# A change to a kernel

A Trainium2 kernel in raw Bass. Each change is traced through the code before it is run; then its result is given, and at the end why.

## The inputs

The reference program's inputs, by name, type and shape:

~~~text
x: float32 [2, 256, 128]
ctx_1024: float32 [2, 512, 128]
L0_attn_w_qkv: float32 [16, 3, 128, 64]
L0_attn_w_o: float32 [1024, 128]
L0_xattn_sim_alpha: float32 [1]
L0_xattn_sim_beta: float32 [1]
L0_ffn_W1: float32 [8, 128, 512]
L0_ffn_b1: float32 [8, 512]
L0_ffn_W2: float32 [8, 512, 128]
L0_ffn_b2: float32 [8, 128]
L0_ffn_Wr: float32 [128, 8]
L0_ffn_br: float32 [8]
~~~

## The kernel

This version passes the check below. Parts that the changes do not touch are left out, as marked.

~~~python
from contextlib import ExitStack
import concourse.bass as bass
from concourse import mybir
F32 = mybir.dt.float32
F32R = mybir.dt.float32r
U32 = mybir.dt.uint32
ALU = mybir.AluOpType
ACT = mybir.ActivationFunctionType
AX_X = mybir.AxisListType.X
P = 128
EPS = 1e-5
def decoder_layer(nc, x, ctx, w_qkv, w_o, sim_alpha, sim_beta, W1, b1, W2, b2, Wr, br, out):
    B, S, D = x.shape
    H, _, _, N = w_qkv.shape
    K = ctx.shape[1]
    E, _, HID = W1.shape
    T = B * S
    TT = T // P
    QT = S // P
    KT = K // P
    PAIRS = H // 2
    STEPS = B * PAIRS
    UNITS = 2 * STEPS
    HC = HID // P
    CH = E * HC
    NE = B * E
    BIASED = 1
    NQK, NP, NPT, NHID, NW, NS = 3, 4, 4, 8, 4, 3
    SCALE = float(N) ** -0.5
    assert D == P and N == 64 and S == 256 and B == 2 and K == 512 and HID == 512 and HC == 4
    with ExitStack() as stack:
        def sb(name, shape, dt=F32):
            return stack.enter_context(nc.sbuf_tensor(name, shape, dt))
        def sem(name):
            return stack.enter_context(nc.semaphore(name))
        ident = sb("ident", [P, P])
# ... lines 37 to 39 left out
        xr = sb("xr", [P, TT, D])
        ctx_sb = sb("ctx_sb", [P, B * KT, D])
        ctxT = sb("ctxT", [P, B, K])
        wqkv = sb("wqkv", [P, 3, H * N])
        wo = sb("wo", [P, PAIRS, D])
        ab = sb("ab", [P, 2])
        nab = sb("nab", [P, 4])
# ... lines 47 to 58 left out
        rstd = sb("rstd", [P, 3, TT])
        xn = sb("xn", [P, TT, D])
        xaT = sb("xaT", [P, T])
        xnT = sb("xnT", [P, T])
        xThi = sb("xThi", [P, T], F32R)
# ... lines 64 to 97 left out
        wgtT = sb("wgtT", [E, T])
        hid = sb("hid", [P, NHID, 2, S])
        bank = [stack.enter_context(nc.psum_tensor(f"bank{n}", [P, 512], F32)) for n in range(8)]
        bank_scores, bank_turned = bank[0:3], bank[3:5]
        bank_proj, bank_o, bank_m = bank[5:8]
        bank_hidden = [bank[2], bank[0], bank[1], bank[3]]
        bank_expert = [bank_proj, bank_o]
        ONE_TURNED = 20
        bank_x = bank_turned[1]
        bank_cross = [bank_m, bank_x]
        def proj_bank(s):
            return bank_turned[1] if s == 1 else bank_proj
        def turned(u):
            return bank_turned[u % 2 if u < ONE_TURNED else 0]
        def norm_bank(m):
            return bank_x if NORMS[m][0] == 2 else bank_m
        ld_ctx, ld_wo, ld_ab, ld_small, ld_b1 = (sem(n) for n in ("ld_ctx", "ld_wo", "ld_ab", "ld_small", "ld_b1"))
        ld_x = [sem(f"ld_x{b}") for b in range(B)]
        ld_w = [sem(f"ld_w{n}") for n in range(8)]
        ld_w1 = [sem(f"ld_w1_{n}") for n in range(E)]
        ld_w2 = [sem(f"ld_w2_{n}") for n in range(E)]
        stored = sem("stored")
        identity_ready = sem("identity_ready")
        zeroed = sem("zeroed")
# ... lines 122 to 131 left out
        xT_psum = sem("xT_psum")
        xaT_ready = sem("xaT_ready")
        ctxT_psum = sem("ctxT_psum")
        ctxT_ready = sem("ctxT_ready")
        b1T_psum = sem("b1T_psum")
        b1_ready = sem("b1_ready")
        x2nT_ready = sem("x2nT_ready")
        x3nT_ready = sem("x3nT_ready")
        x3_split = sem("x3_split")
        v_psum = sem("v_psum")
        v_ready = sem("v_ready")
        proj_psum = sem("proj_psum")
        qk_ready = sem("qk_ready")
        scores_ready = sem("scores_ready")
        max_ready = sem("max_ready")
        exp_ready = sem("exp_ready")
        rden_ready = sem("rden_ready")
        probs_ready = sem("probs_ready")
        pT_psum = sem("pT_psum")
        pT_ready = sem("pT_ready")
# ... lines 152 to 166 left out
        xout_psum = sem("xout_psum")
        x2_ready = sem("x2_ready")
        logit_psum = sem("logit_psum")
        shift_ready = sem("shift_ready")
# ... lines 171 to 177 left out
        h_ready = sem("h_ready")
        eo_psum = sem("eo_psum")
        summed = sem("summed")
        x_t = x.rearrange("b (t p) d -> p (b t) d", p=P)
        out_t = out.rearrange("b (t p) d -> p (b t) d", p=P)
        HALF = H * N // 2
        QUART = HALF // 2
        WPIECES = [(0, 0, QUART), (1, 0, QUART), (2, 0, HALF), (0, QUART, QUART), (1, QUART, QUART),
                   (2, HALF, HALF), (0, HALF, HALF), (1, HALF, HALF)]
        QPIECES = [n for n, piece in enumerate(WPIECES) if piece[0] == 0]
        VPIECES = [(0, 0), (1, 0), (0, 1), (1, 1), (2, 0), (3, 0), (2, 1), (3, 1)]
        NORMS = [(0, 0), (0, 1), (1, 0), (2, 0), (1, 1), (2, 1)]
        block = stack.enter_context(nc.Block())
        @block.sync
        def _(sp):
            def piece(n):
                a, first, count = WPIECES[n]
                sp.dma_start(wqkv[:, a, first:first + count].rearrange("p (h n) -> p h n", n=N),
                             w_qkv[first // N:(first + count) // N, a].rearrange("h d n -> d h n")).then_inc(ld_w[n], 16)
            def first_layer(e):
                if e >= NW:
                    sp.wait_ge(elo_ready, e - NW + 1)
                sp.dma_start(w1raw[:, e % NW], W1[e]).then_inc(ld_w1[e], 16)
            sp.dma_start(xr[:, 0:QT], x_t[:, 0:QT]).then_inc(ld_x[0], 16)
            for n in range(len(WPIECES)):
                piece(n)
            first_layer(0)
            sp.dma_start(ctx_sb[:, :, :], ctx.rearrange("b (c p) d -> p (b c) d", p=P)).then_inc(ld_ctx, 16)
            for e in range(1, NW):
                first_layer(e)
            sp.dma_start(b1r[:, :], b1.rearrange("e (c p) -> (e c) p", p=P)).then_inc(ld_b1, 16)
            sp.dma_start(wo[:, :, :], w_o.rearrange("(c p) d -> p c d", p=P)).then_inc(ld_wo, 16)
            sp.dma_start(ab[:, 0:1], sim_alpha.partition_broadcast(P)).then_inc(ld_ab, 16)
            sp.dma_start(ab[:, 1:2], sim_beta.partition_broadcast(P)).then_inc(ld_ab, 16)
            sp.dma_start(b2s[:, :], b2).then_inc(ld_small, 16)
            sp.dma_start(wr[:, :], Wr).then_inc(ld_small, 16)
            sp.dma_start(brb[:, :], br.partition_broadcast(P)).then_inc(ld_small, 16)
            for e in range(NW, E):
                first_layer(e)
            for e in range(E):
                sp.dma_start(w2[:, e], W2[e].rearrange("(c p) d -> p c d", p=P)).then_inc(ld_w2[e], 16)
            for t in range(TT):
                sp.wait_ge(summed, QT * (E * (t // QT + 1) - 1) + t % QT + 1)
                sp.dma_start(out_t[:, t], xr[:, t]).then_inc(stored, 16)
            sp.wait_ge(stored, 16 * TT)
        @block.gpsimd
        def _(pool):
            def scale_queries(m):
                n = QPIECES[m]
                _, first, count = WPIECES[n]
                pool.wait_ge(ld_w[n], 16)
                nc.gpsimd.tensor_scalar(wqkv[:, 0, first:first + count], wqkv[:, 0, first:first + count], SCALE, 1.0,
                                        ALU.mult, ALU.mult).then_inc(wq_scaled, 1)
            def split_hi(e):
                pool.wait_ge(ld_w1[e], 16)
                nc.gpsimd.tensor_copy(w1hi[:, e], w1raw[:, e % NW]).then_inc(ehi_ready, 1)
            def split_lo(e):
                pool.wait_ge(ehi_ready, e + 1)
                nc.gpsimd.tensor_tensor(w1lo[:, e], w1raw[:, e % NW], w1hi[:, e].bitcast(F32), ALU.subtract)\
                    .then_inc(elo_ready, 1)
            def root(m):
                n, b = NORMS[m]
                pool.wait_ge(var_ready, m + 1)
                nc.gpsimd.tensor_tensor(rstd[:, n, b * QT:(b + 1) * QT], vare[:, n, b * QT:(b + 1) * QT],
                                        half[:, :], ALU.pow).then_inc(rstd_ready, 1)
            def normalise(u):
                pool.wait_ge(rden_ready, u + 1)
                for t in range(QT):
                    last = nc.gpsimd.tensor_scalar(probs[:, u % NP, t], probs[:, u % NP, t], rden[:, u, t:t + 1], 1.0,
                                                   ALU.mult, ALU.mult)
                last.then_inc(probs_ready, 1)
            def offset_exponential(t):
                pool.wait_ge(expn_ready, t + 1)
                nc.gpsimd.tensor_scalar(expn[:, t % QT], expn[:, t % QT], -1.0, -1.0, ALU.mult, ALU.add)\
                    .then_inc(offset_ready, 1)
            def sigmoid(q):
                b, c2 = q // 2, q % 2
                pool.wait_ge(tanh_ready, q + 1)
                half_rows = thT[:, 2 * c2:2 * c2 + 2].rearrange("p c s -> p (c s)")
                nc.gpsimd.tensor_scalar(half_rows, half_rows, 0.5, 0.5, ALU.mult, ALU.add).then_inc(sim_ready, 1)
            def one_hot(t):
                pool.wait_ge(index_ready, t + 1)
                if t >= QT:
                    pool.wait_ge(agg_psum, 2)
                if t == 0:
                    pool.wait_ge(iota_ready, 1)
                nc.gpsimd.tensor_scalar(mask[:, t % QT], iota_k[:, :], idxf[:, t:t + 1], None, ALU.is_equal)\
                    .then_inc(mask_ready, 1)
            nc.gpsimd.memset(ident[:, :], 0.0).then_inc(zeroed, 1)
            nc.gpsimd.memset(half[:, :], -0.5).then_inc(const_ready, 1)
            nc.gpsimd.memset(ones[:, :], 1.0).then_inc(const_ready, 1)
            pool.wait_ge(zeroed, 1)
            nc.gpsimd.affine_select(out=ident[:, :], in_=ident[:, :], compare_op=ALU.not_equal, fill=1.0,
                                    base=0, pattern=[[-1, P]], channel_multiplier=1).then_inc(identity_ready, 1)
            pool.wait_ge(const_ready, 2)
# ... lines 273 to 276 left out
            nc.gpsimd.iota(iota_k[:, :], [[1, K]], base=0, channel_multiplier=0,
                           allow_small_or_imprecise_dtypes=True).then_inc(iota_ready, 1)
            scale_queries(2)
            for i in range(STEPS):
# ... lines 281 to 308 left out
        @block.scalar
        def _(act):
            act.dma_start(xr[:, QT:TT], x_t[:, QT:TT]).then_inc(ld_x[1], 16)
            def copy_xaT(b):
                act.wait_ge(xT_psum, b + 1)
                nc.scalar.activation(xaT[:, b * S:(b + 1) * S], bank_m[:, 0:S], ACT.Copy).then_inc(xaT_ready, 1)
            def copy_v(n):
                act.wait_ge(v_psum, n + 1)
                t, h2 = VPIECES[n]
                nc.scalar.activation(v[:, t, h2 * HALF:(h2 + 1) * HALF], bank_m[:, 0:HALF], ACT.Copy).then_inc(v_ready, 1)
            def exponentials(u):
                act.wait_ge(max_ready, u + 1)
                if u >= NP:
                    act.wait_ge(pT_psum, u - NP + 1)
                for t in range(QT):
                    last = nc.scalar.activation(probs[:, u % NP, t], bank_scores[u % NS][:, t * S:(t + 1) * S], ACT.Exp,
                                                bias=nmax[:, u, t:t + 1], accum_out=den[:, u, t:t + 1])
                last.then_inc(exp_ready, 1)
            def copy_turned(u):
                act.wait_ge(pT_psum, u + 1)
                if u >= NPT:
                    act.wait_ge(av_done, (u - NPT) // 2 + 1)
                nc.scalar.activation(probsT[:, u % NPT].rearrange("p c s -> p (c s)"), turned(u)[:, :],
                                     ACT.Copy).then_inc(pT_ready, 1)
            def copy_x2nT(b):
                act.wait_ge(xT_psum, (3, 5)[b])
                nc.scalar.activation(xnT[:, b * S:(b + 1) * S], bank_m[:, 0:S], ACT.Copy).then_inc(x2nT_ready, 1)
            def sim_exponential(t):
                act.wait_ge(const_ready, 3)
                act.wait_ge(sim_psum, t + 1)
                if t >= QT:
                    act.wait_ge(mask_ready, t - QT + 1)
                nc.scalar.activation(expn[:, t % QT], bank_cross[t % QT][:, :], ACT.Exp, scale=nab[:, 0:1],
                                     bias=nab[:, 1:2]).then_inc(expn_ready, 1)
            def simT_tanh(q):
                b, c2 = q // 2, q % 2
                act.wait_ge(simT_psum, q + 1)
                if b:
                    act.wait_ge(xout_psum, b)
                nc.scalar.activation(thT[:, 2 * c2:2 * c2 + 2].rearrange("p c s -> p (c s)"), bank_cross[c2][:, :], ACT.Tanh,
                                     scale=nab[:, 2:3], bias=nab[:, 3:4]).then_inc(tanh_ready, 1)
            def copy_x3nT(b):
                act.wait_ge(xT_psum, (4, 6)[b])
                nc.scalar.activation(xnT[:, b * S:(b + 1) * S], bank_x[:, 0:S], ACT.Copy).then_inc(x3nT_ready, 1)
            def router_tanh(b):
                act.wait_ge(shift_ready, b + 1)
                nc.scalar.activation(lth[:, b * QT:(b + 1) * QT], lsh[:, b * QT:(b + 1) * QT], ACT.Tanh, scale=0.5)\
                    .then_inc(lth_ready, 1)
            def gelu(p):
                if p == 0:
                    act.wait_ge(b1_ready, 1)
                act.wait_ge(h_psum, p + 1)
                if p >= NHID:
                    act.wait_ge(eo_psum, (p - NHID) // 2 + 1)
                for i in range(2):
                    c = 2 * (p % (2 * E)) + i
                    last = nc.scalar.activation(hid[:, p % NHID, i], bank_hidden[p % 4][:, i * S:(i + 1) * S], ACT.Gelu,
                                                bias=b1s[:, c:c + 1])
                last.then_inc(h_ready, 1)
            copy_xaT(0)
            for i in range(STEPS + 1):
                if i == 11:
                    copy_x2nT(0)
                if i == 12:
                    simT_tanh(0)
                if i < STEPS:
                    exponentials(2 * i)
                if i == 0:
                    copy_v(0)
                if i == 1:
                    copy_xaT(1)
                    copy_v(1)
                if i == 11:
                    sim_exponential(0)
                    sim_exponential(1)
                if i == 12:
                    simT_tanh(1)
                if i >= 1:
                    copy_turned(2 * i - 2)
                if i == 16:
# ... lines 389 to 393 left out
                if i == 15:
                    copy_x3nT(0)
            for n in range(NE):
                if n == 2:
                    copy_x2nT(1)
                if n == 3:
                    sim_exponential(2)
                    sim_exponential(3)
                gelu(2 * n)
                if n == 7:
                    router_tanh(1)
                gelu(2 * n + 1)
                if n == 3:
                    simT_tanh(2)
                    simT_tanh(3)
                if n == 6:
                    copy_x3nT(1)
        @block.tensor
        def _(pe):
            def turn_tiles(m, src):
                b = NORMS[m][1]
                if m == 1:
                    pe.wait_ge(v_ready, 1)
                if NORMS[m][0] == 2:
                    pe.wait_ge(outk_ready, 2 * b + 2)
                for g in range(QT):
                    pe.wait_ge(norm_ready, m * QT + g + 1)
                    last = nc.tensor.transpose(norm_bank(m)[:, g * P:(g + 1) * P], src[:, b * QT + g], ident[:, :])
                last.then_inc(xT_psum, 1)
            def project_v(n):
                t, h2 = VPIECES[n]
                pe.wait_ge(xaT_ready, 1 if n == 0 else 2)
                if h2 == 0:
                    pe.wait_ge(ld_w[2], 16)
                else:
                    pe.wait_ge(ld_w[5], 16)
                if n >= 1:
                    pe.wait_ge(v_ready, n)
                if n == 6:
                    pe.wait_ge(ctxT_ready, 1)
                if n == 7:
                    pe.wait_ge(ctxT_ready, 2)
                nc.tensor.matmul(bank_m[:, 0:HALF], xaT[:, t * P:(t + 1) * P], wqkv[:, 2, h2 * HALF:(h2 + 1) * HALF],
                                 start=True, stop=True).then_inc(v_psum, 1)
            def project(s):
                b, j = s // PAIRS, s % PAIRS
                pe.wait_ge(xaT_ready, b + 1)
                if j < PAIRS // 4:
                    pe.wait_ge(wq_scaled, 1)
                    pe.wait_ge(ld_w[1], 16)
                elif j < PAIRS // 2:
                    pe.wait_ge(wq_scaled, 2)
                    pe.wait_ge(ld_w[4], 16)
                else:
                    pe.wait_ge(wq_scaled, 3)
                    pe.wait_ge(ld_w[7], 16)
                if s >= 2:
                    pe.wait_ge(qk_ready, s)
                for a in range(2):
                    last = nc.tensor.matmul(proj_bank(s)[:, a * S:(a + 1) * S], wqkv[:, a, j * P:(j + 1) * P],
                                            xaT[:, b * S:(b + 1) * S], start=True, stop=True)
                last.then_inc(proj_psum, 1)
            def scores(s):
                pe.wait_ge(qk_ready, s + 1)
                if s >= 1:
                    pe.wait_ge(exp_ready, 2 * s - 1)
                for t in range(QT):
                    for hh in range(2):
                        u, r = 2 * s + hh, slice(hh * N, (hh + 1) * N)
                        last = nc.tensor.matmul(bank_scores[u % NS][:, t * S:(t + 1) * S], qk[r, s % NQK, t * P:(t + 1) * P],
                                                qk[r, s % NQK, S:2 * S], start=True, stop=True)
                        if t == QT - 1:
                            last.then_inc(scores_ready, 1)
            def turn(u):
                pe.wait_ge(probs_ready, u + 1)
                if u == 1:
                    pe.wait_ge(qk_ready, 2)
                if u > ONE_TURNED:
                    pe.wait_ge(pT_ready, u)
                elif u >= 2:
                    pe.wait_ge(pT_ready, u - 1)
                for c in range(QT):
                    for t in range(QT):
                        last = nc.tensor.transpose(turned(u)[:, c * S + t * P:c * S + (t + 1) * P],
                                                   probs[:, u % NP, t, c * P:(c + 1) * P], ident[:, :])
                last.then_inc(pT_psum, 1)
            def attend(s):
                b, j = s // PAIRS, s % PAIRS
                pe.wait_ge(pT_ready, 2 * s + 2)
                pe.wait_ge(v_ready, 4 * b + (2 if j < PAIRS // 2 else 4))
                if s >= 1:
                    pe.wait_ge(oT_ready, s)
                for c in range(QT):
                    for hh in range(2):
                        h = 2 * j + hh
                        last = nc.tensor.matmul(bank_o[hh * N:(hh + 1) * N, 0:S], v[:, b * QT + c, h * N:(h + 1) * N],
                                                probsT[:, (2 * s + hh) % NPT, c], start=(c == 0), stop=(c == QT - 1))
                last.then_inc(av_done, 1)
            def project_out(b, first, count):
                if first == 0:
                    if b == 0:
                        pe.wait_ge(b1_ready, 1)
                        pe.wait_ge(ld_wo, 16)
                    else:
                        pe.wait_ge(x2_ready, b)
                for j in range(first, first + count):
                    s = b * PAIRS + j
                    pe.wait_ge(oT_ready, s + 1)
                    for g in range(QT):
                        last = nc.tensor.matmul(bank_m[:, g * P:(g + 1) * P], oT[:, s, g * P:(g + 1) * P], wo[:, j],
                                                start=(j == 0 and g == 0), stop=(j == PAIRS - 1), skip_group_check=True)
                if first + count == PAIRS:
                    last.then_inc(out_done, 1)
            def turn_context(b):
                pe.wait_ge(ld_ctx, 16)
                pe.wait_ge(v_ready, 6 + b)
                for c in range(KT):
                    last = nc.tensor.transpose(bank_m[:, c * P:(c + 1) * P], ctx_sb[:, b * KT + c], ident[:, :])
                last.then_inc(ctxT_psum, 1)
            def turn_b1():
                pe.wait_ge(ld_b1, 16)
                pe.wait_ge(v_ready, 8)
                nc.tensor.transpose(bank_m[:, 0:CH], b1r[:, :], ident[0:CH, 0:CH]).then_inc(b1T_psum, 1)
            def similarity(t):
                pe.wait_ge(x2nT_ready, t // QT + 1)
                if t == 1:
                    pe.wait_ge(pT_ready, ONE_TURNED)
                if t == TT - 1:
                    pe.wait_ge(bias_ready, 1)
                nc.tensor.matmul(bank_cross[t % QT][:, :], xnT[:, t * P:(t + 1) * P], ctxT[:, t // QT], start=True, stop=True)\
                    .then_inc(sim_psum, 1)
            def similarity_turned(q):
                b, c2 = q // 2, q % 2
                pe.wait_ge(expn_ready, q + 1)
                for i in range(2):
                    c = 2 * c2 + i
                    last = nc.tensor.matmul(bank_cross[c2][:, i * S:(i + 1) * S], ctxT[:, b, c * P:(c + 1) * P],
                                            xnT[:, b * S:(b + 1) * S], start=True, stop=True)
                last.then_inc(simT_psum, 1)
            def aggregate(b):
                pe.wait_ge(xm_ready, QT * (b + 1))
                pe.wait_ge(mask_ready, QT * (b + 1))
                for c in range(KT):
# ... lines 537 to 539 left out
                    for g in range(QT):
                        m = mask[:, g, c * P:(c + 1) * P]
                        nc.tensor.matmul(bank_cross[c2][:, at:at + D + 2], m, xmhi[:, g], start=(g == 0), stop=False)
                        last = nc.tensor.matmul(bank_cross[c2][:, at:at + D], m, xmlo[:, g], start=False, stop=(g == QT - 1))
                    if i == 1:
                        last.then_inc(agg_psum, 1)
            def cross_out(b):
                for c in range(KT):
                    pe.wait_ge(outk_ready, 2 * b + c // 2 + 1)
                    pe.wait_ge(sim_ready, 2 * b + c // 2 + 1)
                    for g in range(QT):
                        last = nc.tensor.matmul(bank_m[:, g * P:(g + 1) * P], thT[:, c, g * P:(g + 1) * P], outk[:, c],
                                                start=(c == 0 and g == 0), stop=(c == KT - 1), skip_group_check=True)
                last.then_inc(xout_psum, 1)
            def logits(b):
                pe.wait_ge(x3nT_ready, b + 1)
                pe.wait_ge(ld_small, 48)
                for g in range(QT):
                    t = b * QT + g
                    last = nc.tensor.matmul(bank_x[:, g * E:(g + 1) * E], xnT[:, t * P:(t + 1) * P], wr[:, :],
                                            start=True, stop=True)
                last.then_inc(logit_psum, 1)
            def turn_weights(b):
                pe.wait_ge(wgt_ready, b + 1)
                for g in range(QT):
                    last = nc.tensor.transpose(bank_x[0:E, g * P:(g + 1) * P], wgt[:, b * QT + g], ident[:, :])
                last.then_inc(wgtT_psum, 1)
            def biases(b):
                pe.wait_ge(wgtT_ready, b + 1)
                for g in range(QT):
                    t = b * QT + g
                    last = nc.tensor.matmul(bank_x[:, g * P:(g + 1) * P], wgtT[:, t * P:(t + 1) * P], b2s[:, :],
                                            start=True, stop=True)
                last.then_inc(bias_psum, 1)
            def hidden(p):
# ... lines 575 to 577 left out
                if p < 3:
                    pe.wait_ge(exp_ready, UNITS - 2 + p)
                elif p == 3:
                    pe.wait_ge(pT_ready, UNITS)
                else:
                    pe.wait_ge(h_ready, p - 3)
                if b == 0:
                    pe.wait_ge(elo_ready, e + 1)
                tok = slice(b * S, (b + 1) * S)
                for i in range(2):
                    cols = slice((p % 2 * 2 + i) * P, (p % 2 * 2 + i + 1) * P)
                    dst = bank_hidden[p % 4][:, i * S:(i + 1) * S]
                    nc.tensor.matmul(dst, w1hi[:, e, cols], xThi[:, tok], start=True, stop=False)
                    nc.tensor.matmul(dst, w1hi[:, e, cols], xTlo[:, tok], start=False, stop=False)
                    last = nc.tensor.matmul(dst, w1lo[:, e, cols], xThi[:, tok], start=False, stop=True)
                last.then_inc(h_psum, 1)
            def expert_out(n):
                b, e = n // E, n % E
                pe.wait_ge(h_ready, 2 * n + 2)
                if b == 0:
                    pe.wait_ge(ld_w2[e], 16)
                if n == 0:
                    pe.wait_ge(qk_ready, STEPS)
                elif n == 1:
                    pe.wait_ge(oT_ready, STEPS)
                else:
                    pe.wait_ge(summed, QT * (n - 1))
                for g in range(QT):
                    for c in range(HC):
                        last = nc.tensor.matmul(bank_expert[n % 2][:, g * P:(g + 1) * P],
                                                hid[:, (2 * n + c // 2) % NHID, c % 2, g * P:(g + 1) * P], w2[:, e, c],
                                                start=(c == 0), stop=(c == HC - 1))
                last.then_inc(eo_psum, 1)
            pe.wait_ge(identity_ready, 1)
            turn_tiles(0, xn)
            project(0)
            project(1)
            for i in range(STEPS):
                scores(i)
                if i == 14:
                    aggregate(0)
                if i >= 2:
                    attend(i - 2)
                if i == 11:
                    similarity(0)
                    similarity(1)
                if i == 12:
                    similarity_turned(1)
                if i >= 1:
                    turn(2 * i - 2)
                if i == 0:
                    project_v(0)
                    turn_tiles(1, xn)
                if 1 <= i < 8:
                    project_v(i)
                if i == 8:
                    project_out(0, 0, 3)
                if i + 2 < STEPS:
                    project(i + 2)
                if i == 9:
                    project_out(0, 7, 1)
                if i >= 1:
                    turn(2 * i - 1)
                if i == 5:
                    turn_context(0)
                if i == 6:
                    turn_context(1)
                if i == 7:
                    turn_b1()
                if i == 8:
                    project_out(0, 3, 4)
                if i == 10:
                    turn_tiles(2, xn)
                if i == 11:
                    similarity_turned(0)
                if i == 14:
                    cross_out(0)
                if i == 15:
                    turn_tiles(3, xn)
            project_out(1, 0, 6)
            attend(STEPS - 2)
            logits(0)
            turn(UNITS - 2)
            hidden(0)
            turn(UNITS - 1)
            hidden(1)
            project_out(1, 6, 1)
            attend(STEPS - 1)
            hidden(2)
            project_out(1, 7, 1)
            hidden(3)
            for n in range(NE):
                if n == 0:
                    turn_weights(0)
# ... lines 672 to 675 left out
                expert_out(n)
                if n + 2 < NE:
                    hidden(2 * n + 4)
                if n == 0:
                    turn_tiles(4, xn)
                if n == 4:
                    cross_out(1)
                if n == 5:
                    turn_tiles(5, xn)
                if n + 2 < NE:
                    hidden(2 * n + 5)
                if n == 2:
# ... lines 688 to 698 left out
        def _(dve):
            steps = [0]
            step_of = {}
            def done(ins):
                steps[0] += 1
                ins.then_inc(step_done, 1)
                return steps[0]
            def after(step):
                dve.wait_ge(step_done, step)
            def layernorm_stats(m, src):
                n, b = NORMS[m]
                for t in range(b * QT, (b + 1) * QT):
                    s = done(nc.vector.bn_stats(stats[:, n, t], src[:, t]))
                after(s)
                for t in range(b * QT, (b + 1) * QT):
                    s = done(nc.vector.bn_aggr(mv[:, n, t], stats[:, n, t]))
                after(s)
                nc.vector.tensor_scalar(vare[:, n, b * QT:(b + 1) * QT], mv[:, n, b * QT:(b + 1) * QT, 1], EPS, None,
                                        ALU.add).then_inc(var_ready, 1)
            def layernorm_apply(m, src, dst):
                n, b = NORMS[m]
                dve.wait_ge(rstd_ready, m + 1)
                for t in range(b * QT, (b + 1) * QT):
                    nc.vector.tensor_scalar(dst[:, t], src[:, t], mv[:, n, t, 0:1], rstd[:, n, t:t + 1],
                                            ALU.subtract, ALU.mult).then_inc(norm_ready, 1)
            def copy_qk(s):
                dve.wait_ge(proj_psum, s + 1)
                if s >= NQK:
                    dve.wait_ge(scores_ready, 2 * (s - NQK) + 2)
                nc.vector.tensor_copy(qk[:, s % NQK], proj_bank(s)[:, :]).then_inc(qk_ready, 1)
            def copy_v(n):
                dve.wait_ge(v_psum, n + 1)
                t, h2 = VPIECES[n]
                nc.vector.tensor_copy(v[:, t, h2 * HALF:(h2 + 1) * HALF], bank_m[:, 0:HALF]).then_inc(v_ready, 1)
            def row_max(u):
                dve.wait_ge(scores_ready, u + 1)
                nc.vector.tensor_reduce(nmax[:, u], bank_scores[u % NS].rearrange("p (t s) -> p t s", s=S), AX_X, ALU.max,
                                        negate=True).then_inc(max_ready, 1)
            def reciprocal(u):
                dve.wait_ge(exp_ready, u + 1)
                nc.vector.reciprocal(rden[:, u], den[:, u]).then_inc(rden_ready, 1)
            def copy_o(s):
                dve.wait_ge(av_done, s + 1)
                nc.vector.tensor_copy(oT[:, s], bank_o[:, 0:S]).then_inc(oT_ready, 1)
            def residual(b):
                dve.wait_ge(out_done, b + 1)
                g = slice(b * QT, (b + 1) * QT)
                nc.vector.tensor_tensor(xr[:, g], bank_m[:, 0:S].rearrange("p (t d) -> p t d", d=D), xr[:, g],
                                        ALU.add).then_inc(x1_ready, 1)
                dve.wait_ge(x1_ready, b + 1)
                layernorm_stats(2 + 2 * b, xr)
            def add_normalised(b):
                m = 2 + 2 * b
                g = slice(b * QT, (b + 1) * QT)
                dve.wait_ge(norm_ready, QT * (m + 1))
                step_of["normalised added", b] = done(nc.vector.tensor_tensor(xr[:, g], xr[:, g], xn[:, g], ALU.add))
            def largest(t):
                dve.wait_ge(offset_ready, t + 1)
                step_of["largest", t] = done(nc.vector.max(top8[:, t], expn[:, t % QT]))
            def choose(t):
                after(step_of["largest", t])
                s = done(nc.vector.max_index(idx8[:, t], top8[:, t], expn[:, t % QT]))
                step_of["similarity", t] = done(nc.vector.reciprocal(smax[:, t:t + 1], top8[:, t, 0:1]))
                after(s)
                nc.vector.tensor_copy(idxf[:, t:t + 1], idx8[:, t, 0:1]).then_inc(index_ready, 1)
            def weight_token(t):
                g = t % QT
                after(step_of["similarity", t])
                if t >= QT:
                    dve.wait_ge(agg_psum, 2)
                s = done(nc.vector.tensor_scalar(xm[:, g], xn[:, t], smax[:, t:t + 1], -1.0, ALU.mult, ALU.mult))
                after(s)
                after(done(nc.vector.tensor_copy(xmhi[:, g, 0:D], xm[:, g])))
                nc.vector.tensor_tensor(xmlo[:, g], xm[:, g], xmhi[:, g, 0:D].bitcast(F32), ALU.subtract).then_inc(xm_ready, 1)
# ... lines 773 to 786 left out
            def cross_residual(b):
                g = slice(b * QT, (b + 1) * QT)
                dve.wait_ge(xout_psum, b + 1)
                after(step_of["normalised added", b])
                nc.vector.tensor_tensor(xr[:, g], bank_m[:, 0:S].rearrange("p (t d) -> p t d", d=D), xr[:, g],
                                        ALU.add).then_inc(x2_ready, 1)
                dve.wait_ge(x2_ready, b + 1)
                layernorm_stats(3 + 2 * b, xr)
            def split_x3(b):
                tok = slice(b * S, (b + 1) * S)
                dve.wait_ge(x3nT_ready, b + 1)
                after(done(nc.vector.tensor_copy(xThi[:, tok], xnT[:, tok])))
                nc.vector.tensor_tensor(xTlo[:, tok], xnT[:, tok], xThi[:, tok].bitcast(F32), ALU.subtract)\
                    .then_inc(x3_split, 1)
# ... lines 801 to 826 left out
            def copy_wgtT(b):
                dve.wait_ge(wgtT_psum, b + 1)
                nc.vector.tensor_copy(wgtT[:, b * S:(b + 1) * S], bank_x[0:E, 0:S]).then_inc(wgtT_ready, 1)
            def scale_and_offset():
                dve.wait_ge(ld_ab, 32)
                nc.vector.tensor_scalar(nab[:, 0:2], ab[:, :], -1.0, None, ALU.mult)
                nc.vector.tensor_scalar(nab[:, 2:4], ab[:, :], 0.5, None, ALU.mult).then_inc(const_ready, 1)
            def copy_context(b):
                dve.wait_ge(ctxT_psum, b + 1)
                nc.vector.tensor_copy(ctxT[:, b], bank_m[:, :]).then_inc(ctxT_ready, 1)
            def copy_b1():
                dve.wait_ge(b1T_psum, 1)
                nc.vector.tensor_copy(b1s[:, :], bank_m[:, 0:CH]).then_inc(b1_ready, 1)
            def add_biases(b, n):
                dve.wait_ge(bias_psum, b + 1)
                if n:
                    dve.wait_ge(summed, QT * n)
                g = slice(b * QT, (b + 1) * QT)
                nc.vector.tensor_tensor(xr[:, g], bank_x[:, 0:S].rearrange("p (t d) -> p t d", d=D), xr[:, g],
                                        ALU.add).then_inc(bias_ready, 1)
            def weight_expert(n):
                b, e = n // E, n % E
                dve.wait_ge(eo_psum, n + 1)
                if e == 0:
                    dve.wait_ge(wgt_ready, b + 1)
                    dve.wait_ge(x2_ready, b + 1)
                if e == BIASED:
                    dve.wait_ge(bias_ready, b + 1)
                for g in range(QT):
                    t = b * QT + g
                    if e:
                        dve.wait_ge(summed, QT * (n - 1) + g + 1)
                    nc.vector.scalar_tensor_tensor(out=xr[:, t], in0=bank_expert[n % 2][:, g * P:(g + 1) * P],
                                                   scalar=wgt[:, t, e:e + 1], in1=xr[:, t], op0=ALU.mult, op1=ALU.add)\
                        .then_inc(summed, 1)
            dve.wait_ge(ld_x[0], 16)
            layernorm_stats(0, xr)
            layernorm_apply(0, xr, xn)
            dve.wait_ge(ld_x[1], 16)
            layernorm_stats(1, xr)
            copy_qk(0)
            copy_qk(1)
            layernorm_apply(1, xr, xn)
            dve.wait_ge(const_ready, 2)
            nc.vector.tensor_copy(xmhi[:, :, D:D + 2], ones[:, :].unsqueeze(1).to_broadcast([P, QT, 2])).then_inc(ones_ready, 1)
            for i in range(STEPS + 2):
                if i == 6:
                    copy_context(0)
                if i == 7:
                    copy_context(1)
                if i == 8:
                    copy_b1()
                    scale_and_offset()
                if i == 15:
                    cross_residual(0)
                if i == 16:
                    split_x3(0)
                if i < STEPS:
                    row_max(2 * i)
                    row_max(2 * i + 1)
                if i == 10:
                    layernorm_apply(2, xr, xn)
                if i == 13:
                    weight_token(1)
                if i == 14:
                    context_rows(0)
                if i == 15:
                    layernorm_apply(3, xr, xn)
                if i == 17:
                    router_weights(0)
                if 0 <= i - 2 < STEPS:
                    copy_o(i - 2)
                if i == 16:
                    router_shift(0)
                if i == 11:
                    add_normalised(0)
                if i < STEPS:
                    reciprocal(2 * i)
                if i == 12:
                    largest(1)
                    choose(1)
                if 2 <= i < 8:
                    copy_v(i)
                if i + 2 < STEPS:
                    copy_qk(i + 2)
                if i == 12:
                    weight_token(0)
                if i < STEPS:
                    reciprocal(2 * i + 1)
                if i == 9:
                    residual(0)
                if i == 11:
                    largest(0)
                    choose(0)
            residual(1)
            copy_wgtT(0)
            layernorm_apply(4, xr, xn)
            for n in range(NE):
                weight_expert(n)
                if n == 0:
# ... lines 927 to 938 left out
                if n == 4:
                    cross_residual(1)
                    layernorm_apply(5, xr, xn)
                if n == 5:
                    split_x3(1)
# ... lines 944 to 951 left out
_INS = ["x", "ctx_1024", "L0_attn_w_qkv", "L0_attn_w_o", "L0_xattn_sim_alpha", "L0_xattn_sim_beta",
        "L0_ffn_W1", "L0_ffn_b1", "L0_ffn_W2", "L0_ffn_b2", "L0_ffn_Wr", "L0_ffn_br"]
def kernel(**inputs):
# ... lines 955 to 959 left out
    for name in _INS:
        a = np.ascontiguousarray(inputs[name])
        arrays[name] = a
        args.append(nc.dram_tensor(name, a.shape, mybir.dt.from_np(a.dtype), kind="ExternalInput").ap())
    out = nc.dram_tensor("out", inputs["x"].shape, F32, kind="ExternalOutput").ap()
    decoder_layer(nc, *args, out)
    r = run_bass_kernel_spmd(nc, [arrays], core_ids=[0])
    return r.results[0]["out"]
~~~

## The check

Each version is built for the chip and then run in the instruction-level simulator with its race detector on. The run must end, and the outputs must be finite and agree with the reference within bounds. A version can fail by a data race, a semaphore race, a deadlock, NaN or inf, wrong values, a read of memory that it has not written, or a refusal by the build. The simulator fills memory that was never written with NaN and refuses most reads of bytes that still belong to an earlier tile.

## Change 1, to the kernel above

~~~diff
--- before.py
+++ after.py
@@ -105,6 +105,8 @@
         ONE_TURNED = 20
         bank_x = bank_turned[1]
         bank_cross = [bank_m, bank_x]
+        def v_bank(n):
+            return bank_o if n in (1, 3) else bank_m
         def proj_bank(s):
             return bank_turned[1] if s == 1 else bank_proj
         def turned(u):
@@ -139,7 +141,8 @@
         x3nT_ready = sem("x3nT_ready")
         x3_split = sem("x3_split")
         v_psum = sem("v_psum")
-        v_ready = sem("v_ready")
+        v_first = sem("v_first")
+        v_rest = sem("v_rest")
         proj_psum = sem("proj_psum")
         qk_ready = sem("qk_ready")
         scores_ready = sem("scores_ready")
@@ -315,7 +318,7 @@
             def copy_v(n):
                 act.wait_ge(v_psum, n + 1)
                 t, h2 = VPIECES[n]
-                nc.scalar.activation(v[:, t, h2 * HALF:(h2 + 1) * HALF], bank_m[:, 0:HALF], ACT.Copy).then_inc(v_ready, 1)
+                nc.scalar.activation(v[:, t, h2 * HALF:(h2 + 1) * HALF], v_bank(n)[:, 0:HALF], ACT.Copy).then_inc(v_first, 1)
             def exponentials(u):
                 act.wait_ge(max_ready, u + 1)
                 if u >= NP:
@@ -359,14 +362,17 @@
                     act.wait_ge(b1_ready, 1)
                 act.wait_ge(h_psum, p + 1)
                 if p >= NHID:
-                    act.wait_ge(eo_psum, (p - NHID) // 2 + 1)
+                    act.wait_ge(eo_psum, QT * ((p - NHID) // 2 + 1))
                 for i in range(2):
                     c = 2 * (p % (2 * E)) + i
                     last = nc.scalar.activation(hid[:, p % NHID, i], bank_hidden[p % 4][:, i * S:(i + 1) * S], ACT.Gelu,
                                                 bias=b1s[:, c:c + 1])
                 last.then_inc(h_ready, 1)
             copy_xaT(0)
+            copy_v(0)
             for i in range(STEPS + 1):
+                if i == 2:
+                    copy_xaT(1)
                 if i == 11:
                     copy_x2nT(0)
                 if i == 12:
@@ -374,9 +380,6 @@
                 if i < STEPS:
                     exponentials(2 * i)
                 if i == 0:
-                    copy_v(0)
-                if i == 1:
-                    copy_xaT(1)
                     copy_v(1)
                 if i == 11:
                     sim_exponential(0)
@@ -400,9 +403,9 @@
                     sim_exponential(2)
                     sim_exponential(3)
                 gelu(2 * n)
-                if n == 7:
+                gelu(2 * n + 1)
+                if n == 8:
                     router_tanh(1)
-                gelu(2 * n + 1)
                 if n == 3:
                     simT_tanh(2)
                     simT_tanh(3)
@@ -410,10 +413,18 @@
                     copy_x3nT(1)
         @block.tensor
         def _(pe):
+            def keep_busy(count):
+                for _ in range(count):
+                    nc.tensor.matmul(bank_o[:, 0:P], ident[:, :], ident[:, :], start=True, stop=True)
+            def values_copied(n):
+                if n < 2:
+                    pe.wait_ge(v_first, n + 1)
+                else:
+                    pe.wait_ge(v_rest, n - 1)
             def turn_tiles(m, src):
                 b = NORMS[m][1]
                 if m == 1:
-                    pe.wait_ge(v_ready, 1)
+                    values_copied(2)
                 if NORMS[m][0] == 2:
                     pe.wait_ge(outk_ready, 2 * b + 2)
                 for g in range(QT):
@@ -422,18 +433,16 @@
                 last.then_inc(xT_psum, 1)
             def project_v(n):
                 t, h2 = VPIECES[n]
-                pe.wait_ge(xaT_ready, 1 if n == 0 else 2)
+                pe.wait_ge(xaT_ready, 1 if n < 4 else 2)
                 if h2 == 0:
                     pe.wait_ge(ld_w[2], 16)
                 else:
                     pe.wait_ge(ld_w[5], 16)
-                if n >= 1:
-                    pe.wait_ge(v_ready, n)
-                if n == 6:
-                    pe.wait_ge(ctxT_ready, 1)
-                if n == 7:
-                    pe.wait_ge(ctxT_ready, 2)
-                nc.tensor.matmul(bank_m[:, 0:HALF], xaT[:, t * P:(t + 1) * P], wqkv[:, 2, h2 * HALF:(h2 + 1) * HALF],
+                if n in (2, 3):
+                    values_copied(n - 2)
+                elif n > 4:
+                    values_copied(n - 1)
+                nc.tensor.matmul(v_bank(n)[:, 0:HALF], xaT[:, t * P:(t + 1) * P], wqkv[:, 2, h2 * HALF:(h2 + 1) * HALF],
                                  start=True, stop=True).then_inc(v_psum, 1)
             def project(s):
                 b, j = s // PAIRS, s % PAIRS
@@ -480,7 +489,8 @@
             def attend(s):
                 b, j = s // PAIRS, s % PAIRS
                 pe.wait_ge(pT_ready, 2 * s + 2)
-                pe.wait_ge(v_ready, 4 * b + (2 if j < PAIRS // 2 else 4))
+                values_copied(1)
+                values_copied(4 * b + (1 if j < PAIRS // 2 else 3) if s else 3)
                 if s >= 1:
                     pe.wait_ge(oT_ready, s)
                 for c in range(QT):
@@ -492,7 +502,7 @@
             def project_out(b, first, count):
                 if first == 0:
                     if b == 0:
-                        pe.wait_ge(b1_ready, 1)
+                        pe.wait_ge(ctxT_ready, 2)
                         pe.wait_ge(ld_wo, 16)
                     else:
                         pe.wait_ge(x2_ready, b)
@@ -506,13 +516,16 @@
                     last.then_inc(out_done, 1)
             def turn_context(b):
                 pe.wait_ge(ld_ctx, 16)
-                pe.wait_ge(v_ready, 6 + b)
+                if b == 0:
+                    values_copied(7)
+                else:
+                    pe.wait_ge(b1_ready, 1)
                 for c in range(KT):
                     last = nc.tensor.transpose(bank_m[:, c * P:(c + 1) * P], ctx_sb[:, b * KT + c], ident[:, :])
                 last.then_inc(ctxT_psum, 1)
             def turn_b1():
                 pe.wait_ge(ld_b1, 16)
-                pe.wait_ge(v_ready, 8)
+                pe.wait_ge(ctxT_ready, 1)
                 nc.tensor.transpose(bank_m[:, 0:CH], b1r[:, :], ident[0:CH, 0:CH]).then_inc(b1T_psum, 1)
             def similarity(t):
                 pe.wait_ge(x2nT_ready, t // QT + 1)
@@ -607,10 +620,13 @@
                         last = nc.tensor.matmul(bank_expert[n % 2][:, g * P:(g + 1) * P],
                                                 hid[:, (2 * n + c // 2) % NHID, c % 2, g * P:(g + 1) * P], w2[:, e, c],
                                                 start=(c == 0), stop=(c == HC - 1))
-                last.then_inc(eo_psum, 1)
+                    last.then_inc(eo_psum, 1)
             pe.wait_ge(identity_ready, 1)
+            keep_busy(10)
             turn_tiles(0, xn)
+            keep_busy(1)
             project(0)
+            project_v(0)
             project(1)
             for i in range(STEPS):
                 scores(i)
@@ -626,23 +642,32 @@
                 if i >= 1:
                     turn(2 * i - 2)
                 if i == 0:
-                    project_v(0)
-                    turn_tiles(1, xn)
-                if 1 <= i < 8:
-                    project_v(i)
+                    project_v(1)
+                if i == 1:
+                    project_v(3)
+                if 2 <= i < 6:
+                    project_v(i + 2)
+                if i == 6:
+                    turn_context(0)
+                if i == 7:
+                    turn_context(1)
                 if i == 8:
                     project_out(0, 0, 3)
                 if i + 2 < STEPS:
                     project(i + 2)
+                if i == 0:
+                    project_v(2)
                 if i == 9:
                     project_out(0, 7, 1)
+                if i == 14:
+                    cross_out(0)
+                if i == 15:
+                    project_out(1, 0, 3)
                 if i >= 1:
                     turn(2 * i - 1)
-                if i == 5:
-                    turn_context(0)
+                if i == 1:
+                    turn_tiles(1, xn)
                 if i == 6:
-                    turn_context(1)
-                if i == 7:
                     turn_b1()
                 if i == 8:
                     project_out(0, 3, 4)
@@ -650,11 +675,9 @@
                     turn_tiles(2, xn)
                 if i == 11:
                     similarity_turned(0)
-                if i == 14:
-                    cross_out(0)
                 if i == 15:
                     turn_tiles(3, xn)
-            project_out(1, 0, 6)
+            project_out(1, 3, 3)
             attend(STEPS - 2)
             logits(0)
             turn(UNITS - 2)
@@ -729,7 +752,7 @@
             def copy_v(n):
                 dve.wait_ge(v_psum, n + 1)
                 t, h2 = VPIECES[n]
-                nc.vector.tensor_copy(v[:, t, h2 * HALF:(h2 + 1) * HALF], bank_m[:, 0:HALF]).then_inc(v_ready, 1)
+                nc.vector.tensor_copy(v[:, t, h2 * HALF:(h2 + 1) * HALF], v_bank(n)[:, 0:HALF]).then_inc(v_rest, 1)
             def row_max(u):
                 dve.wait_ge(scores_ready, u + 1)
                 nc.vector.tensor_reduce(nmax[:, u], bank_scores[u % NS].rearrange("p (t s) -> p t s", s=S), AX_X, ALU.max,
@@ -846,7 +869,6 @@
                                         ALU.add).then_inc(bias_ready, 1)
             def weight_expert(n):
                 b, e = n // E, n % E
-                dve.wait_ge(eo_psum, n + 1)
                 if e == 0:
                     dve.wait_ge(wgt_ready, b + 1)
                     dve.wait_ge(x2_ready, b + 1)
@@ -854,6 +876,7 @@
                     dve.wait_ge(bias_ready, b + 1)
                 for g in range(QT):
                     t = b * QT + g
+                    dve.wait_ge(eo_psum, QT * n + g + 1)
                     if e:
                         dve.wait_ge(summed, QT * (n - 1) + g + 1)
                     nc.vector.scalar_tensor_tensor(out=xr[:, t], in0=bank_expert[n % 2][:, g * P:(g + 1) * P],
@@ -870,11 +893,7 @@
             dve.wait_ge(const_ready, 2)
             nc.vector.tensor_copy(xmhi[:, :, D:D + 2], ones[:, :].unsqueeze(1).to_broadcast([P, QT, 2])).then_inc(ones_ready, 1)
             for i in range(STEPS + 2):
-                if i == 6:
-                    copy_context(0)
                 if i == 7:
-                    copy_context(1)
-                if i == 8:
                     copy_b1()
                     scale_and_offset()
                 if i == 15:
@@ -905,10 +924,16 @@
                 if i == 12:
                     largest(1)
                     choose(1)
-                if 2 <= i < 8:
-                    copy_v(i)
+                if i == 1:
+                    copy_v(3)
+                if 2 <= i < 6:
+                    copy_v(i + 2)
+                if i in (6, 7):
+                    copy_context(i - 6)
                 if i + 2 < STEPS:
                     copy_qk(i + 2)
+                if i == 0:
+                    copy_v(2)
                 if i == 12:
                     weight_token(0)
                 if i < STEPS:
~~~

### Trace

1. The hunks, in diff order.
   - `v_bank(n)`: pieces 1 and 3 go to `bank_o` (bank 6), the others to `bank_m` (bank 7).
   - `v_ready` splits into `v_first` (scalar copies) and `v_rest` (vector copies).
   - Scalar: `copy_v` uses `v_bank` and `v_first`; `gelu` waits `eo_psum` in units of `QT`; `copy_v(0)`, `copy_v(1)`, `copy_xaT(1)` and `router_tanh(1)` move.
   - Tensor: `keep_busy` and `values_copied` are new; waits change in `turn_tiles`, `project_v`, `attend`, `project_out`, `turn_context` and `turn_b1`; `expert_out` increments `eo_psum` once per `g`.
   - The tensor schedule moves `project_v`, `turn_tiles(1)`, `turn_context`, `turn_b1`, `cross_out(0)` and part of `project_out(1, ...)`.
   - Vector: `copy_v` increments `v_rest`; `weight_expert` waits per `g`; `copy_context`, `copy_b1` and `copy_v` move.

2. `keep_busy` reads `ident` and writes `bank_o[:, 0:P]`. Is `ident` complete? `pe.wait_ge(identity_ready, 1)` stands just before it. Each matmul is fp32 128x128 with `start=True, stop=True`. The next writer, `project_v(1)`, is on the same engine, and the Trainium skill's PSUM page says matmuls start and complete in program order. The dummy data is overwritten by a fresh group.

3. The V pieces by number. Piece 0 writes `bank_m` after `xaT_ready` 1, when `copy_xaT(0)` has finished reading. Piece 1 writes `bank_o`. Piece 2 waits `v_first` 1, so `bank_m` is free; piece 3 waits `v_first` 2, so `bank_o` is free. `turn_tiles(1)` waits `values_copied(2)`, that is `v_rest` 1. Piece 4 waits `xaT_ready` 2, met after `copy_xaT(1)` has read `bank_m`. Pieces 5, 6 and 7 wait `v_rest` 3, 4 and 5, where copy n gives `v_rest` n - 1. Each semaphore has one incrementing engine, so no cross-engine count can be mistaken.

4. Can `attend(0)` overwrite `bank_o` while piece 3 is being copied? It parses as `(4*b + ...) if s else 3`, so at s = 0 it waits `v_first` 2 and `v_rest` 2; both copies are done. For data: s = 1 needs pieces 0 and 1 (`v_first` 2); j = 4 needs 2 and 3 (`v_rest` 2); s = 8 needs 4 and 5 (`v_rest` 4); s = 15 needs 6 and 7 (`v_rest` 6). All are covered.

5. Does the new early order deadlock? At i = 0 the tensor queue runs scores(0), project_v(1), project(2), project_v(2). Scalar has `copy_v(0)` ahead of `exponentials(0)`, and it needs only project_v(0). Vector runs copy_qk(2), then copy_v(2), then reciprocal(1). At i = 1, turn(0), project_v(3), project(3), turn(1) and turn_tiles(1) need rden 2 from vector i = 0 and norm_ready 4 from before the loop. `copy_xaT(1)` on scalar at i = 2 then sees `xT_psum` 2, and project_v(4) on the tensor engine follows. No cycle shows.

6. Context and b1. At i = 6 `turn_context(0)` waits `v_rest` 6, given by copy_v(7) at vector i = 5. `turn_b1` waits `ctxT_ready` 1 from the same trip. `copy_b1` opens vector trip 7, and its producer needs only turn(11), hence reciprocal(11) from trip 5. `turn_context(1)` waits `b1_ready` 1, and `project_out(0, 0, 3)` waits `ctxT_ready` 2. Every reuse of `bank_m` is closed.

7. `cross_out(0)` now precedes turn(27). It needs `outk_ready` 2 and `sim_ready` 2; the printed producers on scalar and vector do not need turn(27). The pool ordering is left out. `project_out(1, 0, 3)` at i = 15 waits `x2_ready` 1, after `cross_residual(0)` has read `bank_m`, and `oT_ready` 11. Its open group in `bank_m` meets no other writer before `project_out(1, 3, 3)`: `turn_tiles(3)` uses `bank_x`, and attend uses `bank_o`.

8. `gelu` counts. For p = 8 the wait is 2 * 1 = 2, both halves of expert 0; for p = 31 it is 2 * 12 = 24, through expert 11, which used slots 6 and 7. Slot 31 % 8 = 7 is free. The scaled count matches.

9. `router_tanh(1)` now runs after gelu(17). gelu(17) needs hidden(17), issued at n = 6. The places of `turn_weights(1)`, `router_shift` and `router_weights` are left out, so whether anything waits backwards on it cannot be decided from the printed lines.

10. `expert_out(n)` now has `last.then_inc(eo_psum, 1)` inside the `g` loop. After four matmuls into `bank_expert[n % 2][:, 0:P]`, `eo_psum` becomes 2n + 1, and the tensor engine goes straight on to `[:, P:2 * P]`. `weight_expert(n)` at g = 0 waits `eo_psum, QT * n + g + 1`, also 2n + 1, then reads `bank_expert[n % 2][:, 0:P]` on the vector engine. Is the read ordered with the second half's writes? Columns 0..127 are bytes 0..511 of the bank, and columns 128..255 are bytes 512..1023. Both halves lie in one 2 KiB bank and span all four quadrants.

11. What could separate them? The old `dve.wait_ge(eo_psum, n + 1)` did, because the increment followed both halves; it is removed. The g = 1 matmuls have no wait between them and g = 0, so nothing holds them for the vector read. For n = 2 the vector engine waits eo_psum 5 and summed 3; if experts 0 and 1 are already summed, the read starts at the moment the g = 1 matmuls begin. At n = 15 the values are 31 and 32, with the same window. The bytes are disjoint, so no value is read early.

12. Do disjoint columns make it safe? The Trainium skill's PSUM page says they do not: a tensor write and a vector read in the same bank and quadrant raise a collision even at disjoint columns, and synchronisation must go by bank. `summed` protects only the later reuse by expert n + 2. For n = 0 the vector engine may arrive late, but over 16 experts the overlap is likely; whichever way timing falls, no order exists between the two accesses.

13. The first half of the schedule closes on its semaphores. The strongest fault is the unordered vector read of `bank_proj` or `bank_o` against the g = 1 matmuls into the same bank, present on every schedule as a missing order. A deadlock around `router_tanh(1)` is only possible and rests on lines left out. The remaining doubt is whether the detector treats disjoint columns of one bank as a conflict. The forecast is a data race of the bank-conflict kind.

Verdict before the run: it fails with a data race (chance of passing: 25 in 100).

### Result

The version failed with a data race.

~~~text
PsumBankConflict: PSUM bank conflict (core 0): DVE READ(bank5) and the earlier PE WRITE(bank5) both use PSUM bank 5, partitions 0-31, and nothing orders them: the earlier instruction is PE instruction #422 and engine DVE is only synchronized with PE instructions through #418.
Prior Instruction I-1399 :  PE Matmult out=[dt.float32@bank5_set+128:[[512, 128], [1, 128]]] in=[dt.float32@w2_set+384:[[4096, 128], [1, 128]], dt.float32@hid_set+896:[[4096, 128], [1, 128]]] start_tensor_calc=False stop_tensor_calc=True tile_size=(128, 128) tile_position=(0, 0)  update:S[eo_psum]++1
Current Instruction I-2204 : DVE TensorScalarPtr wait:S[eo_psum]>=1 out=[dt.float32@xr_set:[[512, 128], [1, 128]]] in=[dt.float32@bank5_set:[[512, 128], [1, 128]], dt.float32@wgt_set:[[32, 128], [1, 1]], dt.float32@xr_set:[[512, 128], [1, 128]]] op0=AluOpType.mult reverse0=False op1=AluOpType.add reverse1=False apply_transpose=False is_tensor_scalar_addr=False is_scalar_tensor_tensor=True is_tensor_tensor_scan=False negate_second_output=False  update:S[summed]++1
~~~

## Trying a fix

Steps 10 to 12 found it: PE #422 is `expert_out(0)`'s last g = 1 matmul into `bank5_set+128`, four past #418, which DVE's `S[eo_psum]>=1` covers. The read must wait for both halves; no other printed bank is plainly free to separate them.

~~~diff
--- before.py
+++ after.py
@@ -877,5 +877,5 @@
                 for g in range(QT):
                     t = b * QT + g
-                    dve.wait_ge(eo_psum, QT * n + g + 1)
+                    dve.wait_ge(eo_psum, QT * (n + 1))
                     if e:
                         dve.wait_ge(summed, QT * (n - 1) + g + 1)
~~~

At n = 0 both reads now wait for 2, after all eight matmuls into bank 5; at n = 15 they wait for 32, the final count. `gelu` keeps its units, and `expert_out(n)` still waits for both reads of expert n - 2 before reusing the bank. No new cyclic wait shows. The main doubt is the moved `router_tanh(1)` beside left-out router lines, which the first stop could have hidden; the printed dependencies favour a pass. Chance of passing: 86 in 100.

The patched version passed the check.

The run confirms that waiting for `QT * (n + 1)` cures the conflict; the patched version was not run on a chip. It gives up the first half's read beside the second half's matmuls, and leaves the odd `eo_psum` counts without a printed waiter. "no other printed bank is plainly free" is false at n = 15: `pe.wait_ge(h_ready, 2 * n + 2)` waits 32, so every `gelu` has read the `bank_hidden` banks; a half placed there could be read early.

## Why change 1 failed

The deciding rule is on the Trainium skill's PSUM page: a tensor write and a vector read of one bank and quadrant at the same time collide even at disjoint columns, with an error and mostly wrong data for the reader. The message reports such a pair with nothing to order it. Before the change `eo_psum` rose after both halves, so `dve.wait_ge(eo_psum, n + 1)` held every read back. A chip would be harmed whenever the two overlap in time (not run).

The trace in hindsight. Steps 10 to 12 decided it: the split increment, one shared bank, and the bank-level rule. Recounted, their numbers hold: `eo_psum` 2n + 1, the n = 2 waits of 5 and 3, and n = 15 at 31 and 32.

The doubt in step 13 about disjoint columns is settled: the checker objects by bank and partitions, not by columns. Step 6's "needs only turn(11)" is too narrow: `turn_b1` also waits for `ld_b1` and for `ctxT_ready` 1, the latter from vector trip 6, so no cycle follows. Steps 7 and 9 rested partly on left-out lines. The patched version keeps the moved `router_tanh(1)` and `cross_out(0)`, so neither deadlocks in the simulator.

To carry over. When a completion increment is split so that a reader can start on half of a PSUM result, check whether the other half is still being written in the same 2 KiB bank and quadrants; disjoint columns do not separate the accesses.
